# A change to a kernel

A Trainium2 kernel in raw Bass. Each change is traced through the code before it is run; then its result is given, and at the end why.

## The inputs

From the reference program:

~~~python
kernel_name = 'mk_adj_preln_d2_adj_r2_a79ab7'
~~~

The reference program's inputs, by name, type and shape:

~~~text
x: float32 [16, 512, 128]
adj: float32 [512, 512]
L0_gnn_alpha_train: float32 [512]
L0_gnn_w: float32 [128, 128]
L0_gnn_d: float32 [128]
L0_gnn_fc_in_w: float32 [128, 128]
L0_gnn_fc_in_b: float32 [128]
L1_gnn_W: float32 [128, 384]
~~~

## The kernel

This version passes the check below. Parts that the changes do not touch are left out, as marked.

~~~python
import math
from collections import namedtuple
from contextlib import ExitStack
import concourse.bass as bass
# ... lines 5 to 11 stand in the diff
HEADS = 4
HD = D // HEADS
T = N // 128
GB = 4
NG = B // GB
STEPS = 8
DT = 1.0 / STEPS
ROWS = 68
EPS = 1e-5
NEG = -1e30
SCALE = float(HD) ** -0.5
CREDIT = 1
WARM_START = 20
LOOP_BATCHES = 2
def wait(eng, sem, value):
    if isinstance(value, int) and value <= 0:
        return
    eng.wait_ge(sem, value)
def nothing(*_):
    pass
Steps = namedtuple("Steps", "u v z y back tail", defaults=[nothing] * 6)
Programs = namedtuple("Programs", "sync gpsimd scalar vector tensor")
def settle(eng, waits_met):
    eng.sem_inc(waits_met, 1)
def twin(nc, ctx, name, shape):
# ... lines 37 to 46 left out
def split3(eng, psum, pairs, first=True, last=True):
    mm = None
    for n, ((lh, ll), (rh, rl)) in enumerate(pairs):
        eng.matmul(psum, lh, rh, start=(first and n == 0), stop=False)
        eng.matmul(psum, lh, rl, start=False, stop=False)
        mm = eng.matmul(psum, ll, rh, start=False, stop=(last and n == len(pairs) - 1))
# ... lines 53 to 61 left out
def norm_stats(dve, nm, n, src, tiles):
    for t in tiles:
# ... lines 64 to 80 left out
def norm_scale(dve, nm, src, dst, tiles):
    for t in tiles:
        ins = dve.tensor_scalar(dst(t), src(t), nm.mv[:, t, 0:1], nm.std[:, t:t + 1], ALU.subtract, ALU.mult)
# ... lines 84 to 98 left out
def first_norm_load(eng, ln, x, g, b):
    wait(eng, ln.norm.norm_done, GB * g + b - 1)
    eng.dma_start(ln.x_ln[b % 2][:, :, :],
                  batch_of(x, GB * g + b).rearrange("o (p t) d -> p (o t) d", t=T)).then_inc(ln.xl_in[b % 2], 16)
def first_norm_dve(dve, ln, g, b, part):
# ... lines 104 to 109 left out
    elif part == 1:
        norm_var(dve, ln.norm, n)
    elif part == 2:
# ... lines 113 to 118 left out
def first_norm_act(act, ln, g, b):
# ... lines 120 to 124 left out
    act.activation(ln.u0_h[:, b, :, :], ln.u0[:, b, :, :], ACT.Copy).then_inc(ln.u0h_done, 1)
# ... lines 126 to 131 left out
def setup_stage(nc, ctx, sem, x, adj, alpha, w, d, fcw, fcb, wqkv, keep, ln):
    def sb(name, shape, dt=F32):
        return ctx.enter_context(nc.sbuf_tensor(name, shape, dt))
    a_nat = sb("a_nat", [128, T, N])
# ... lines 136 to 144 left out
    p_nat = sb("p_nat", [128, T, N])
    p_h = sb("p_h", [128, T, N], F32R)
    p_l = sb("p_l", [128, T, N], F32R)
# ... lines 148 to 155 left out
    src = sb("src", [128, 3, 3, D])
# ... lines 157 to 159 left out
    s_rows = sb("s_rows", [ROWS, N], F32R)
# ... lines 161 to 200 left out
    def gpsimd(pool):
# ... lines 202 to 229 left out
        for r, at in enumerate((0, 1, 2, 2)):
            cols = f_pad[:, at, r:r + 65:32]
            pool.tensor_scalar(cols, cols, f_b[:, 0:1], None, ALU.add).then_inc(pad_done, 1)
# ... lines 233 to 237 left out
        for k in range(STEPS, -1, -1):
            if STEPS - k in (1, 2, 3, 5):
                pool.wait_ge(q_done, (1, 2, 3, 5).index(STEPS - k) + 1)
# ... lines 241 to 249 left out
    def scalar(act):
# ... lines 251 to 257 left out
        def high_row(t):
            act.wait_ge(p_done, t + 1)
            act.activation(p_h[:, t, :], p_nat[:, t, :], ACT.Copy).then_inc(ph_done, 1)
        def q_copy(n):
            bank, lo, hi = Q_BANKS[n]
            act.wait_ge(q_mm, n + 1)
            act.activation(q_pow[:, lo:hi, :].rearrange("p j e -> p (j e)"), bank, ACT.Copy).then_inc(q_done, 1)
        high_row(0)
        act.wait_ge(wt_mm, 1)
        act.activation(w_t[:, :], ps_w[:, 0:D], ACT.Copy).then_inc(wt_done, 1)
        high_row(1)
        act.wait_ge(d_done, 2)
        act.activation(w_td[:, :], ps_w[:, 0:D], ACT.Copy, scale=d_dt[:, 0:1]).then_inc(wt_done, 1)
# ... lines 271 to 273 left out
        def high_power(k, m):
            act.wait_ge(pow_mm, k * T + m + 1)
            act.activation(keep["pH"][k][:, m, :], bank_p(k, m)[:, :], ACT.Copy).then_inc(pow_h, 1)
# ... lines 277 to 279 left out
        for t in range(T):
            junk = q_bin[:, :, :, :].rearrange("p r i e -> p (r i e)")[:, N * (t % 2):N * (t % 2 + 1)]
            wait(act, sum_done, t - 1)
            act.activation(junk, p_nat[:, t, :], ACT.Copy, accum_out=s_one[:, t:t + 1]).then_inc(sum_done, 1)
        act.wait_ge(sum_done, T)
        act.wait_ge(pick_done, 4)
        for c in pick:
            act.activation(spread(c, 2), three_times(s_one[:, :]), ACT.Copy).then_inc(col_high, 1)
        q_copy(2)
        act.wait_ge(ln.eps_done, 1)
        for n, (k, m) in enumerate(GROUPS):
# ... lines 291 to 295 left out
            elif n // 2 < GB - 1:
                first_norm_act(act, ln, 0, n // 2)
            if n == BIN_AT:
                act.wait_ge(c_mm, 1)
                act.activation(c_rows[:, :], ps_p[0][0:ROWS, 0:3 * D], ACT.Copy).then_inc(c_high, 1)
            if n == SRC_AT:
                act.wait_ge(q_in, 16)
                act.activation(keep["wH"][:, :], w_qkv[:, :], ACT.Copy).then_inc(qw_h, 1)
            if n == SRC_AT + 1:
                for j in range(3):
                    act.wait_ge(r_add, j + 1)
                    act.activation(keep["rH"][:, j, :], src[:, j, :, :].rearrange("p i e -> p (i e)"),
                                   ACT.Copy).then_inc(r_h, 1)
    def scalar_g(act):
        for t in range(T):
            act.wait_ge(g_mm, t + 1)
            act.activation(keep["g"][:, t, :], bank_g(t), ACT.Copy).then_inc(g_done, 1)
    def vector(dve):
# ... lines 314 to 320 left out
        col(dve.tensor_scalar(e_col[:, :], e_col[:, :], 1.0, None, ALU.add))
        col(dve.reciprocal(s_col[:, :], e_col[:, :]))
        col(dve.tensor_scalar(s_col[:, :], s_col[:, :], 0.5 * DT, None, ALU.mult))
        col(dve.tensor_scalar(c_col[:, :], s_col[:, :], -1.0, 1.0 - DT, ALU.mult, ALU.add))
        dve.wait_ge(ident_done, 2)
        def rows(t):
            dve.wait_ge(adj_in[t], 16)
            dst = p_nat[:, t, :].rearrange("p (u q) -> p u q", u=T)
            nat = a_nat[:, t, :].rearrange("p (q u) -> p u q", u=T)
            col(dve.tensor_scalar(dst, nat, s_col[:, t:t + 1], None, ALU.mult))
            diag = p_nat[:, t, t * 128:(t + 1) * 128]
            dve.scalar_tensor_tensor(out=diag, in0=ident[:, :], scalar=c_col[:, t:t + 1], in1=diag,
                                     op0=ALU.mult, op1=ALU.add).then_inc(p_done, 1)
        for t in range(T):
            rows(t)
# ... lines 336 to 341 left out
        def source(j):
# ... lines 343 to 345 left out
            else:
                dve.wait_ge(src_add, 1 + sum(STEPS - i for i in range(1, j)))
            if j in (1, 2, 3, 5):
                dve.wait_ge(q_done, (1, 2, 3, 5).index(j) + 1)
            for k in range(STEPS - j):
                at = src[:, k % 3, k // 3, :]
                dve.scalar_tensor_tensor(out=at, in0=q_pow[:, j, :], scalar=DT * math.comb(k + j, k),
                                         in1=dt_i[:, :] if j == 1 else at, op0=ALU.mult, op1=ALU.add).then_inc(src_add, 1)
# ... lines 354 to 359 left out
        for n, (k, m) in enumerate(GROUPS):
            low(k, m)
            if n == ROWS_AT + 1:
                dve.wait_ge(rs_mm, 1)
                dve.wait_ge(const_done, 6)
                dve.tensor_scalar(s_rows[:, :], ps_w[0:ROWS, :], one[0:ROWS, 0:1], None, ALU.add).then_inc(s_high, 1)
                dve.wait_ge(s_high, 1)
                dve.scalar_tensor_tensor(out=s_rows[32:36, :], in0=ps_w[32:36, :], scalar=one[32:36, 0:1],
                                         in1=s_rows[32:36, :].bitcast(F32), op0=ALU.add,
# ... lines 369 to 378 left out
            if n == SRC_AT:
                dve.wait_ge(src_add, 1 + sum(range(1, STEPS)))
                for j in range(3):
                    dve.wait_ge(r_mm, j + 1)
                    at = src[:, j, :, :].rearrange("p i e -> p (i e)")
                    dve.tensor_tensor(at, ps_c[:, j, 0:3 * D], at, ALU.add).then_inc(r_add, 1)
# ... lines 385 to 387 left out
    def tensor(pe):
# ... lines 389 to 392 left out
        def rows(t):
# ... lines 394 to 402 left out
        rows(0)
        keep_warm(pe, ps_c[:, 2, :], ident, 3)
        rows(1)
        keep_warm(pe, ps_c[:, 2, :], ident, 3)
        rows(2)
        pe.wait_ge(wt_done, 2)
        pe.matmul(Q_BANKS[0][0], w_td[:, :], w_t[:, :], start=True, stop=True).then_inc(q_mm, 1)
        rows(3)
        q_power(1, 1, 1, 2)
        keep_warm(pe, ps_c[:, 2, :], ident, 4)
        def power(k, m):
            if (k, m) != (1, 0):
                pe.wait_ge(pow_l, (k - 1) * T + m + 1)
            rows = slice(m * 128, (m + 1) * 128)
            high, low = keep["pH"][k - 1], keep["pL"][k - 1]
            bank = bank_p(k, m)
            def part(left, right, ready, first=False, last=False):
                for c in range(T):
                    ready(c)
                    mm = pe.matmul(bank[:, :], left[:, c, rows], right[:, c, :],
# ... lines 423 to 439 left out
        def row_sums():
# ... lines 441 to 443 left out
            for part, name in enumerate(("pH", "pL")):
# ... lines 445 to 460 left out
        for n, (k, m) in enumerate(GROUPS):
# ... lines 462 to 484 left out
def ode_stage(nc, ctx, sem, x, adj, x1_dram, qk_dram, v_dram, keep, ln):
    def sb(name, shape, dt=F32):
        return ctx.enter_context(nc.sbuf_tensor(name, shape, dt))
# ... lines 488 to 492 left out
    ht_h = [sb(f"ht_h{i}", [128, N], F32R) for i in range(2)]
    ht_l = [sb(f"ht_l{i}", [128, N], F32R) for i in range(2)]
    qk = [sb(f"qk{i}", [128, 2, N], F32R) for i in range(2)]
    vt, vt_raw = zip(*(twin(nc, ctx, f"vt{i}", [128, N]) for i in range(2)))
    v_nat = sb("v_nat", [128, N])
# ... lines 498 to 500 left out
    ut = sb("ut", [128, 2 * 2 * 3, N], F32R)
    ut_h, ut_l = ([ut[:, 6 * i + 3 * part:6 * i + 3 * part + 3, :] for i in range(2)] for part in range(2))
    v, v_raw = twin(nc, ctx, "v", [128, 3, T, GB, D])
    assert T * GB * D == 4 * N
# ... lines 505 to 528 left out
        sem(n) for n in ("ln2_st", "ln2_var", "ln2_std", "ln2_rs", "ln2_sh"))
# ... lines 530 to 541 left out
    def qk_parts(kind, pair, c):
# ... lines 543 to 545 left out
        return [part[:, 2 + which, :, :].rearrange("p b d -> p (b d)") for part in ((z_h, z_l), (v2_h, v2_l))[pair]]
    SPLIT = [i for i, (kind, _) in enumerate(BACK) if kind in "tqk"]
    VT = [i for i, (kind, _) in enumerate(BACK) if kind == "vt"]
    VN = [i for i, (kind, _) in enumerate(BACK) if kind == "v"]
    def freed(i, pair):
        if i in SPLIT:
            return kl_done, len(SPLIT) * pair + SPLIT.index(i) + 1
        if i in VT:
            return vt_done, len(VT) * pair + VT.index(i) + 1
        return vn_done, len(VN) * pair + VN.index(i) + 1
# ... lines 556 to 568 left out
    def tail_made(item):
        if item in SEQ:
            return k_mm, NB * (PR + 1) - 2 + SEQ.index(item) + 1
        return k_mm, NB * PR + item + 1
    def tail_high(item):
        return kh_done, len(SPLIT) * PR + 2 + HALVES.index(item) + 1
    def tail_low(item):
        return kl_done, len(SPLIT) * PR + 2 + HALVES.index(item) + 1
    def tail_freed(item):
# ... lines 578 to 581 left out
        if item in VN:
            return vn_done, len(VN) * PR + VN.index(item) + 1
        kind, c = item
        return (vt_done, len(VT) * PR + 1 + c + 1) if kind == "vt" else (tv_done, c + 1)
    def tail_bank(item):
        if item in SEQ:
            return SEQ_BANKS[SEQ.index(item) % len(SEQ_BANKS)]
        return HT_BANKS[item[1]] if item in HALVES and item not in EARLY else REST_BANKS[REST.index(item) % len(REST_BANKS)]
# ... lines 590 to 595 left out
    def tail_out_of(item):
# ... lines 597 to 604 left out
        row = 2 * ("q", "k").index(kind)
        return [tail_slab(c)[:, row + part, :] for part in range(2)]
    keep["bank_free"] = [tail_freed(i) for i in (("t", 2), ("k", 3), ("v", 2), ("t", 3), ("vt", 2), ("q", 3), ("vt", 3), ("v", 3))]
    keep["stored"] = [*((s, CREDIT + 16 * 2 * LAST) for s in qk_out), *((s, CREDIT + 32 * 2 * LAST) for s in qk1_out),
                      (v_out, CREDIT + 16 * GB * LAST)]
    keep["saved"] = [*keep["stored"], (x1_out, 16 * GB * LAST), (v_mm, T * B)]
    def group(g, steps, prev=True, following=True):
        def back(pair, lo, hi):
            if prev:
                steps.back(g - 1, pair, lo, hi)
# ... lines 615 to 619 left out
        back(0, 0, 2)
        steps.v(g, GB - 1, following)
        back(0, 2, 8)
        for t in range(T):
            steps.z(g, t)
            if t < 2:
                back(0, 8 + t, 9 + t)
            if t == 2:
                back(1, 0, 2)
        if not last:
            back(1, 2, 8)
        for t in range(T):
            steps.y(g, t)
            if t < 2 and not last:
                back(1, 8 + t, 9 + t)
    def run(eng, steps):
        group(0, steps, prev=False)
        with eng.Fori(1, NG - 1) as g:
# ... lines 638 to 642 left out
    def sync(sp):
# ... lines 644 to 657 left out
        def y_step(g, t):
            if not last_group(g):
                return
            if t == 0:
                wait(sp, ln.u_mm, 3 * B)
                wait(sp, ln.u0l_done, B)
                sp.dma_start(ln.u0[:, :, :, :].rearrange("p b t d -> p b (t d)"),
                             adj.rearrange("(p t) m -> p t m", t=T)).then_inc(keep["adj_in"], 16)
                for s, done in zip((*qk_out, *qk1_out), (16, 16, 32, 32)):
                    wait(sp, s, CREDIT + done * 2 * (LAST - 1))
# ... lines 668 to 671 left out
        def tail():
            def store_qk(b, row, src, done):
                rows = src.shape[1]
                sp.dma_start(batch_of(qk_dram, b)[:, :, row:row + rows, :].rearrange("o p s n -> p (o s) n"),
                             src.bitcast(F32)).then_inc(done, 16)
# ... lines 677 to 680 left out
            for item in [*EARLY, *SEQ]:
                if item in REST:
                    kind, c = BACK[item]
                    b = GB * LAST - 2 + c
                    if kind in ("q", "k"):
# ... lines 686 to 689 left out
                        else:
                            for part, src in enumerate((v2_h, v2_l)):
# ... lines 692 to 700 left out
                if kind in ("q", "k"):
                    row = 2 * ("q", "k").index(kind)
# ... lines 703 to 707 left out
        def back(g, pair, lo, hi):
            for i, (kind, c) in list(enumerate(BACK))[lo:hi]:
                b = 2 * pair + c
                if kind in ("q", "k"):
                    which = 0 if kind == "q" else 1
                    wait(sp, kl_done, len(SPLIT) * (2 * g + pair) + SPLIT.index(i) + 1)
                    if c == 0:
                        dst = batch_of(qk_dram, GB * g + b)[:, :, 2 * which:2 * which + 2, :].rearrange("o p s n -> p (o s) n")
                        sp.dma_start(dst, qk[which][:, :, :].bitcast(F32)).then_inc(qk_out[which], 16)
                    else:
                        for part, src in enumerate(qk_parts(kind, pair, c)):
                            row = 2 * which + part
                            dst = batch_of(qk_dram, GB * g + b)[:, :, row:row + 1, :].rearrange("o p s n -> p (o s n)")
                            sp.dma_start(dst, src.bitcast(F32)).then_inc(qk1_out[which], 16)
                if kind == "v":
                    wait(sp, vn_done, 2 * (2 * g + pair) + c + 1)
                    sp.dma_start(batch_of(v_dram, GB * g + b).rearrange("o p n -> p (o n)"), v_nat[:, :]).then_inc(v_out, 16)
        for s in (*qk_out, *qk1_out, v_out):
            sp.sem_inc(s, CREDIT)
        run(sp, Steps(u=u_step, v=v_step, y=y_step, back=back, tail=tail))
    def gpsimd(pool):
        def v_step(g, b, following):
# ... lines 730 to 736 left out
            pool.tensor_tensor(v[:, 0, :, b, :], v[:, 0, :, b, :], x_res[:, :, :], ALU.add).then_inc(xv_done, 1)
# ... lines 738 to 744 left out
        def tail():
            wait(pool, keep["adj_in"], 16)
            wait(pool, ln.u_mm, 3 * B)
# ... lines 748 to 752 left out
    def scalar(act):
        def u_step(g, b, prev):
            for k in range(3):
# ... lines 756 to 758 left out
                act.activation(ut_h[b % 2][:, k, :], u_bank(b, k)[:, :], ACT.Copy).then_inc(uh_done, 1)
# ... lines 760 to 784 left out
        def tail():
            def high(item):
# ... lines 787 to 791 left out
                elif item[0] == "t":
# ... lines 793 to 798 left out
                act.activation(tail_out_of(item)[0], tail_bank(item)[:, :], ACT.Copy).then_inc(kh_done, 1)
            def rest_vt(i):
# ... lines 801 to 803 left out
                act.activation(vt[c][:, :], tail_bank(i)[:, :], ACT.Copy).then_inc(vt_done, 1)
            def tail_vt(c):
                wait(act, *tail_made(("vt", c)))
                wait(act, *tail_made(LATE[c] if c < 2 else ("v", c - 2)))
                act.activation(vt[c % 2][:, :], tail_bank(("vt", c))[:, :], ACT.Copy).then_inc(vt_done, 1)
            def rest_v(i):
                wait(act, *tail_made(i))
                if BACK[i][1] == 0:
                    wait(act, v_out, CREDIT + 16 * 2 * PR)
                    act.activation(v_nat[:, :], tail_bank(i)[:, :], ACT.Copy).then_inc(vn_done, 1)
                else:
                    wait(act, xv_done, B)
                    act.activation(x_res[:, :, :].rearrange("p t d -> p (t d)"), tail_bank(i)[:, :], ACT.Copy).then_inc(vn_done, 1)
# ... lines 817 to 843 left out
        def v_step(g, b, following):
# ... lines 845 to 853 left out
            act.activation(v2_h[:, :, b, :], v[:, 2, :, b, :], ACT.Copy).then_inc(v2h_done, 1)
        def z_step(g, t):
# ... lines 856 to 861 left out
            act.activation(z_h[:, t, :, :], v[:, 1, t, :, :], ACT.Copy).then_inc(zh_done, 1)
        def back(g, pair, lo, hi):
            pr = 2 * g + pair
            for i, (kind, c) in list(enumerate(BACK))[lo:hi]:
                wait(act, k_mm, NB * pr + i + 1)
                src = BACK_BANKS[i % NK][:, :]
                if kind == "t":
                    if pair:
                        wait(act, k_mm, NB * (pr - 1) + VT[c] + 1)
                    act.activation(ht_h[c][:, :], src, ACT.Copy).then_inc(kh_done, 1)
                elif kind in ("q", "k"):
                    if c == 0:
                        wait(act, qk_out[0 if kind == "q" else 1], CREDIT + 16 * pr)
                    act.activation(qk_parts(kind, pair, c)[0], src, ACT.Copy).then_inc(kh_done, 1)
                elif kind == "vt":
                    if pair:
                        wait(act, k_mm, NB * (pr - 1) + VN[c] + 1)
                    act.activation(vt[c][:, :], src, ACT.Copy).then_inc(vt_done, 1)
                else:
                    wait(act, v_out, CREDIT + 16 * (2 * pr + c))
                    act.activation(v_nat[:, :], src, ACT.Copy).then_inc(vn_done, 1)
        run(act, Steps(u=u_step, v=v_step, back=back, z=z_step, y=y_step, tail=tail))
    def vector(dve):
# ... lines 885 to 912 left out
        def tail():
            def low(item):
                wait(dve, *tail_high(item))
                hi, dst = tail_out_of(item)
                if item not in EARLY and item[0] == "t" and item[1] < 2:
                    wait(dve, *tail_made(VT[item[1]]))
                dve.tensor_tensor(dst, tail_bank(item)[:, :], hi.bitcast(F32), ALU.subtract).then_inc(kl_done, 1)
# ... lines 920 to 948 left out
        def v_step(g, b, following):
            for t in range(T):
# ... lines 951 to 959 left out
                dve.tensor_tensor(v[:, :, t, b, :], ps_v[t % 2][:, 0:3 * D].rearrange("p (j d) -> p j d", j=3),
                                  keep["g"][:, t, :].rearrange("p (j d) -> p j d", j=3), ALU.add).then_inc(v_add, 1)
                if following:
                    first_norm_dve(dve, ln, g + 1, b, t)
        def z_step(g, t):
            wait(dve, z_mm, T * g + t + 1)
            wait(dve, v_add, T * GB * (g + 1))
            dve.tensor_tensor(v[:, 1, t, :, :], ps_z[t % 2][:, :].rearrange("p (b d) -> p b d", b=GB),
                              v[:, 1, t, :, :], ALU.add).then_inc(z_add, 1)
        def y_step(g, t):
            wait(dve, y_mm, T * g + t + 1)
            wait(dve, xv_done, GB * (g + 1))
            dve.tensor_tensor(v[:, 0, t, :, :], ps_z[t % 2][:, :].rearrange("p (b d) -> p b d", b=GB),
                              v[:, 0, t, :, :], ALU.add).then_inc(x1_add, 1)
# ... lines 974 to 976 left out
        def back(g, pair, lo, hi):
            pr = 2 * g + pair
            for i, (kind, c) in list(enumerate(BACK))[lo:hi]:
                if i not in SPLIT:
                    continue
                wait(dve, kh_done, len(SPLIT) * pr + SPLIT.index(i) + 1)
                src = BACK_BANKS[i % NK][:, :]
                if kind == "t":
                    if pair:
                        wait(dve, k_mm, NB * (pr - 1) + VT[c] + 1)
                    dst, high = ht_l[c][:, :], ht_h[c][:, :]
                else:
                    if c == 0:
                        wait(dve, qk_out[0 if kind == "q" else 1], CREDIT + 16 * pr)
                    high, dst = qk_parts(kind, pair, c)
                dve.tensor_tensor(dst, src, high.bitcast(F32), ALU.subtract).then_inc(kl_done, 1)
        run(dve, Steps(u=u_step, v=v_step, back=back, z=z_step, y=y_step, tail=tail))
    def tensor(pe):
# ... lines 995 to 1017 left out
        def v_step(g, b, following):
            nb = GB * g + b
            wait(pe, ul_done, 3 * nb + 3)
            if isinstance(g, int) and (g, b) == (0, 0):
                wait(pe, keep["powers"], 3 * T)
                for s, value in keep["weights"]:
                    wait(pe, s, value)
            for t in range(T):
                wait(pe, v_add, T * nb + t - 1)
                rows = slice(t * 128, (t + 1) * 128)
                split3(pe, ps_v[t % 2][:, 0:3 * D], [((ut_h[b % 2][:, k, rows], ut_l[b % 2][:, k, rows]),
                                                     (keep["rH"][:, k, :], keep["rL"][:, k, :]))
                                                    for k in range(3)]).then_inc(v_mm, 1)
        def cube(g, t, src_h, src_l, high_done, low_done):
            rows = slice(t * 128, (t + 1) * 128)
            high, low = (keep[part][2] for part in ("pH", "pL"))
            for m in range(T):
# ... lines 1035 to 1037 left out
                pe.matmul(ps_z[t % 2][:, :], high[:, m, rows], src, start=(m == 0), stop=False)
                pe.matmul(ps_z[t % 2][:, :], low[:, m, rows], src, start=False, stop=False)
            for m in range(T):
                if t == 0:
                    low_done(m)
                mm = pe.matmul(ps_z[t % 2][:, :], high[:, m, rows], src_l[:, m, :, :].rearrange("p b d -> p (b d)"),
# ... lines 1044 to 1078 left out
        def back(g, pair, lo, hi):
            pr = 2 * g + pair
            for i, (kind, c) in list(enumerate(BACK))[lo:hi]:
# ... lines 1082 to 1084 left out
                elif pair:
                    wait(pe, *freed(max(j for j in range(NB) if j % NK == i), pr - 1))
                if kind == "t":
                    b = 2 * pair + c
# ... lines 1089 to 1091 left out
                elif kind == "v":
# ... lines 1093 to 1101 left out
        def turn(t):
            if t == 0:
                for i in (VT[1], SPLIT[-1]):
                    wait(pe, *freed(i, PR - 1))
                wait(pe, v_add, T * B)
# ... lines 1107 to 1109 left out
        def tail():
# ... lines 1111 to 1119 left out
            def rest(i):
                kind, c = BACK[i]
                n = REST.index(i)
                if n < 2:
                    wait(pe, kl_done, len(SPLIT) * PR + n + 1)
                elif n < 4:
# ... lines 1126 to 1130 left out
            def seq(item):
                n = SEQ.index(item)
# ... lines 1133 to 1149 left out
            turn(1)
            rest(EARLY[1])
            rest(EARLY[2])
            turn(2)
            rest(EARLY[3])
            rest(EARLY[4])
            rest(EARLY[5])
            turn(3)
            for item in SEQ:
                if item in EARLY_SCORES:
                    keep["early_score"](pe, EARLY_SCORES.index(item))
                seq(item)
        run(pe, Steps(u=u_step, v=v_step, back=back, z=z_step, y=y_step, tail=tail))
    return Programs(sync, gpsimd, scalar, vector, tensor)
def load_qk(sp, qk_dram, keep, b, par):
    src = batch_of(qk_dram, b)
    for slot in range(4):
        for st, part in ((keep["q_st"], slot // 2), (keep["k_st"], 2 + slot % 2)):
            sp.dma_start(st[par][HD * slot:HD * (slot + 1), :, :].bitcast(F32),
                         src[:, :, part:part + 1, :].rearrange("o (h e) s n -> e (o s h) n", e=HD)).then_inc(keep["qk_in"][par], 16)
def attention_stage(nc, ctx, sem, x1_dram, qk_dram, v_dram, out, keep):
    def sb(name, shape, dt=F32):
        return ctx.enter_context(nc.sbuf_tensor(name, shape, dt))
    TILES = T * HEADS
# ... lines 1174 to 1182 stand in the diff
        order = [COPY_AT[n] for n in mine]
        assert order == sorted(order) and order[-1] - TILES < order[0]
    PV_AT = {8: 8, 14: 8}
    OCOPY_AT, RECIP_AT = 15, 14
    OT_AT, FIN_AT = 3, 5
    HALF = N // 2
    assert sum(PV_AT.values()) == HEADS * T and all(n % HEADS == 0 for n in PV_AT.values())
    PV_RANGE = [(sum(PV_AT.get(i, 0) for i in range(n)), sum(PV_AT.get(i, 0) for i in range(n + 1))) for n in range(TILES)]
    S_BANKS = 3
    S_BANK = [n % S_BANKS for n in range(TILES - 1)] + [1]
    S_BACK = [next(k for k in range(1, TILES) if S_BANK[n - k] == S_BANK[n]) for n in range(TILES)]
    mask, q_st, k_st = keep["pL"][1][:, :, :].bitcast(F32), keep["q_st"], keep["k_st"]
    s_ring, s_raw = keep["s_ring"], keep["s_raw"]
# ... lines 1196 to 1202 stand in the diff
    x1 = [sb(f"x1_{i}", [128, T * D]) for i in range(2)]
    o_t, o_raw = twin(nc, ctx, "o_t", [128, N])
# ... lines 1205 to 1211 stand in the diff
    ps_t = [ctx.enter_context(nc.psum_tensor(f"ps_t{i}", [128, N], F32)) for i in range(T_BANKS)]
    ps_o = ctx.enter_context(nc.psum_tensor("ps_o", [128, N], F32))
    ps_n = ps_o
    last_bank = [ps_s[1], ps_o]
    ident_r = keep["ident_r"]
    waits_met = sem("waits_met2")
    qk_in, mask_done, tail_out = keep["qk_in"], keep["mask_done"], keep["tail_out"]
    TAIL_STORED = 16 * GB * (1 + 2 + 1)
# ... lines 1220 to 1227 stand in the diff
        sem(n) for n in ("last_pv", "last_copy", "last_turn", "last_div", "last_add", "last_out"))
    LAST_B, LAST_PAR = B - 1, (B - 1) % 2
    def run(eng, batch, tail, overlay=False):
        batch(0, 0)
        if overlay:
            for s, value in keep["stored"]:
                wait(eng, s, value)
        batch(1, 1)
        with eng.Fori(0, (B - 4) // LOOP_BATCHES) as turn:
            for k in range(LOOP_BATCHES):
                batch(turn * LOOP_BATCHES + (2 + k), k % 2)
        batch(B - 2, 0)
        batch(B - 1, 1)
# ... lines 1241 to 1259 stand in the diff
            wait(sp, pv_mm, CREDIT + b - 1)
            sp.dma_start(v_sb[par][:, :, :].rearrange("p t d -> p (t d)"), batch_of(v_dram, b).rearrange("o p n -> p (o n)")).then_inc(v_in[par], 16)
            wait(sp, o_add, CREDIT + b - 1)
            sp.dma_start(x1[par][:, :], batch_of(x1_dram, b).rearrange("o p t d -> p (o t d)")).then_inc(x_in[par], 16)
        def batch(b, par):
            if not (isinstance(b, int) and b in (0, B - 1)):
                wait(sp, s_mm, CREDIT + TILES * b)
                load_qk(sp, qk_dram, keep, b + 1, 1 - par)
            load_vx(b, par)
            if not (isinstance(b, int) and b < 2):
                store(b - 2, par)
        def store(b, par):
            wait(sp, o_add, CREDIT + b + 1)
            sp.dma_start(batch_of(out, b).rearrange("o (p t) d -> p (o t) d", t=T), o_n[par][:, :]).then_inc(o_out[par], 16)
        for s in o_out:
            sp.sem_inc(s, CREDIT)
        for s, value in keep["saved"]:
            wait(sp, s, value)
        batch(0, 0)
        batch(1, 1)
        wait(sp, tail_out, TAIL_STORED)
        with sp.Fori(0, (B - 4) // LOOP_BATCHES) as turn:
            for k in range(LOOP_BATCHES):
                batch(turn * LOOP_BATCHES + (2 + k), k % 2)
        for b in (B - 2, B - 1):
            batch(b, b % 2)
        store(B - 2, 0)
        for half in range(2):
            wait(sp, last_add, half + 1)
            sp.dma_start(batch_of(out, LAST_B).rearrange("o (p t) d -> p (o t) d", t=T)[:, half * T // 2:(half + 1) * T // 2, :],
                         o_n[LAST_PAR][:, half * HALF:(half + 1) * HALF].rearrange("p (t d) -> p t d", d=D)).then_inc(last_out, 16)
        sp.wait_ge(o_out[0], CREDIT + 16 * B // 2)
        sp.wait_ge(o_out[1], CREDIT + 16 * (B // 2 - 1))
        sp.wait_ge(last_out, 32)
    def parity_count(b, par, each):
        if isinstance(b, int):
            return each * (b // 2 + 1)
        assert each % 2 == 0
        return b * (each // 2) + (each // 2) * (2 - par)
    def gpsimd(pool):
        def add(c, cp):
            wait(pool, o_div, CREDIT + c + 1)
            wait(pool, x_in[cp], parity_count(c, cp, 16))
            pool.tensor_tensor(o_n[cp][:, :], o_n[cp][:, :], x1[cp][:, :], ALU.add).then_inc(o_add, 1)
        def batch(b, par):
            if isinstance(b, int) and b == 1:
                for s, value in keep["stored"]:
                    wait(pool, s, value)
            for p in range(FOLDS if started(b, 1) else 0):
# ... lines 1309 to 1340 stand in the diff
                for m, back in tiles_before(n, ACT_TILES):
                    if started(b, back):
                        copy(m, b - back, (par + back) % 2)
                if n == OCOPY_AT and started(b, 1):
                    wait(act, pv_mm, CREDIT + b)
                    wait(act, o_mm, CREDIT + b - 1)
                    act.activation(o_t[:, :], ps_o[:, :], ACT.Copy).then_inc(o_copy, 1)
                wait(act, s_max, TILES * b + n + 1)
                if n == 0:
                    wait(act, rl_done, b - 1)
                total = None if started(b, 1) and n in FOLDED else lsum[par][:, n:n + 1]
                act.activation(s_ring[:, n % RING, :], s_ring[:, n % RING, :], ACT.Exp,
                               bias=low[:, n:n + 1], scale=-1.0, accum_out=total).then_inc(p_done, 1)
        def tail():
            for m in ACT_TILES:
                if COPY_AT[m] >= TILES:
                    copy(m, LAST_B, LAST_PAR)
            wait(act, o_mm, CREDIT + LAST_B)
            for half in range(2):
                wait(act, last_pv, half + 1)
                act.activation(o_t[:, half * HALF:(half + 1) * HALF], ps_s[2 * half][:, 0:HALF], ACT.Copy).then_inc(last_copy, 1)
        act.sem_inc(o_copy, CREDIT)
        run(act, batch, tail, overlay=True)
    def masked_max(dve, n, b):
        wait(dve, s_mm, CREDIT + TILES * b + n + 1)
        wait(dve, t_mm, TILES * b + n - RING + 1)
        if n in FOLDED and started(b, 1):
            wait(dve, half_done, FOLDS * b + (n - RING) // HEADS + 1)
        settle(dve, waits_met)
        dve.tensor_tensor_reduce(s_ring[:, n % RING, :], ps_s[S_BANK[n]][:, :], mask[:, n // HEADS, :],
                                 -SCALE, 3.0e38, ALU.add, ALU.min, low[:, n:n + 1]).then_inc(s_max, 1)
    def early_max(dve, n):
        dve.wait_ge(mask_done, T)
        masked_max(dve, n, 0)
    def score(pe, n, b, par):
        it, h = divmod(n, HEADS)
        if n == 0:
            wait(pe, qk_in[par], parity_count(b, par, 128))
        if not started(b, 1) and n < S_BANKS:
            wait(pe, *keep["bank_free"][n])
        wait(pe, s_max, TILES * b + n - S_BACK[n] + 1)
        pe.matmul(ps_s[S_BANK[n]][:, :], q_st[par][:, h, it * 128:(it + 1) * 128],
                  k_st[par][:, h, :], start=True, stop=True).then_inc(s_mm, 1)
    def early_score(pe, n):
        if n == 0:
            pe.sem_inc(s_mm, CREDIT)
        score(pe, n, 0, 0)
# ... lines 1388 to 1408 stand in the diff
            wait(dve, o_out[cp], CREDIT + parity_count(c, cp, 16) - 16)
            dve.tensor_tensor(o_n[cp][:, :].rearrange("p (a e) -> p a e", e=HD),
                              ps_n[:, :].rearrange("p (a e) -> p a e", e=HD),
                              l_rec[:, :].rearrange("p (a o) -> p a o", o=1).to_broadcast([128, TILES, HD]),
                              ALU.mult).then_inc(o_div, 1)
        def batch(b, par):
            for n in range(TILES):
                for m, back in tiles_before(n, DVE_TILES):
                    if started(b, back):
                        copy(m, b - back, (par + back) % 2)
                if n == RECIP_AT and started(b, 1):
                    recip(b - 1, 1 - par)
                if started(b, 1) or n >= EARLY_TILES:
                    masked_max(dve, n, b)
                if n == FIN_AT and started(b, 2):
                    finish(b - 2, par)
        def tail():
            late = [m for m in DVE_TILES if COPY_AT[m] >= TILES]
            for m in late[:-1]:
                copy(m, LAST_B, LAST_PAR)
            finish(B - 2, 0)
            copy(late[-1], LAST_B, LAST_PAR)
            recip(LAST_B, LAST_PAR)
            wait(dve, rl_done, B)
            wait(dve, o_out[LAST_PAR], CREDIT + 16 * (LAST_B // 2))
            wait(dve, x_in[LAST_PAR], 16 * (LAST_B // 2 + 1))
            for half in range(2):
                cols = slice(half * HALF, (half + 1) * HALF)
                heads = TILES // 2
                wait(dve, last_turn, half + 1)
                dve.tensor_tensor(o_n[LAST_PAR][:, cols].rearrange("p (a e) -> p a e", e=HD),
                                  last_bank[half][:, cols].rearrange("p (a e) -> p a e", e=HD),
                                  l_rec[:, half * heads:(half + 1) * heads].rearrange("p (a o) -> p a o", o=1).to_broadcast([128, heads, HD]),
                                  ALU.mult).then_inc(last_div, 1)
# ... lines 1443 to 1458 stand in the diff
            mm.then_inc(t_mm, 1)
        def turn_out(c):
            wait(pe, o_copy, CREDIT + c + 1)
            for t in range(T):
                mm = turned(pe, ps_n[:, t * 128:(t + 1) * 128], o_raw[:, t * 128:(t + 1) * 128], ident_r)
            mm.then_inc(o_mm, 1)
        def batch(b, par):
            c, cp = b - 1, 1 - par
            for n in range(TILES):
                if started(b, 1) or n >= EARLY_TILES:
                    score(pe, n, b, par)
                if n >= LAG:
                    transposes(n - LAG, b)
                elif started(b, 1):
                    transposes(TILES + n - LAG, c)
                for k in range(*PV_RANGE[n]) if started(b, 1) else ():
                    j, hh = divmod(k, HEADS)
# ... lines 1476 to 1482 stand in the diff
                    mm = pe.matmul(ps_o[cols, :], v_sb[cp][:, j, cols], p_t[cp][:, hh, j, :],
                                   start=(j == 0), stop=(j == T - 1), tile_position=(0, HD * hh))
                    if k == HEADS * T - 1:
                        mm.then_inc(pv_mm, 1)
                if n == OT_AT and started(b, 2):
                    turn_out(b - 2)
        def last_values(half, lo, hi):
            rows = slice(half * HALF, (half + 1) * HALF)
            for j in range(lo, hi):
                for hh in range(HEADS):
                    cols = slice(HD * hh, HD * (hh + 1))
                    mm = pe.matmul(ps_s[2 * half][cols, 0:HALF], v_sb[LAST_PAR][:, j, cols], p_t[LAST_PAR][:, hh, j, rows],
                                   start=(j == 0), stop=(j == T - 1), tile_position=(0, HD * hh))
            if hi == T:
                mm.then_inc(last_pv, 1)
        def tail():
            early = TILES // 2 - 1
            transposes(TILES - LAG, LAST_B)
# ... lines 1501 to 1507 stand in the diff
            for n in range(TILES - LAG + 2, TILES):
# ... lines 1509 to 1515 stand in the diff
                wait(pe, last_copy, half + 1)
                if half:
                    wait(pe, o_div, CREDIT + LAST_B)
                for t in range(half * T // 2, (half + 1) * T // 2):
                    mm = turned(pe, last_bank[half][:, t * 128:(t + 1) * 128], o_raw[:, t * 128:(t + 1) * 128], ident_r)
                mm.then_inc(last_turn, 1)
        pe.sem_inc(pv_mm, CREDIT)
        pe.sem_inc(o_mm, CREDIT)
        run(pe, batch, tail)
    return Programs(sync, gpsimd, scalar, vector, tensor)
def graph_block(nc, x, adj, alpha, w, d, fcw, fcb, wqkv, out):
    x1_dram = nc.dram_tensor("x1_dram", [B, 128, T, D], F32, kind="Internal").ap()
    qk_dram = nc.dram_tensor("qk_dram", [B, 128, 4, N], F32, kind="Internal").ap()
    v_dram = nc.dram_tensor("v_dram", [B, 128, N], F32, kind="Internal").ap()
    keep = {}
    with ExitStack() as outer:
        keep["ident_r"] = outer.enter_context(nc.sbuf_tensor("ident", [128, 128], F32R))
        keep["ident"] = keep["ident_r"][:, :].bitcast(F32)
        keep["pH"] = [outer.enter_context(nc.sbuf_tensor(f"pH{k}", [128, T, N], F32R)) for k in range(3)]
        keep["pL"] = [outer.enter_context(nc.sbuf_tensor(f"pL{k}", [128, T, N], F32R)) for k in range(3)]
        assert HEADS == T
        keep["q_st"], keep["k_st"] = keep["pH"][0::2], keep["pL"][0::2]
        def sem(name):
            return outer.enter_context(nc.semaphore(name))
# ... lines 1540 to 1543 left out
            def sb(name, shape, dt=F32R):
                return kept.enter_context(nc.sbuf_tensor(name, shape, dt))
# ... lines 1546 to 1582 left out
def kernel(**inputs):
# ... lines 1584 to 1592 left out
    args.append(nc.dram_tensor("out_x", (B, N, D), F32, kind="ExternalOutput").ap())
# ... lines 1594 to 1596 left out
~~~

## The check

Each version is built for the chip and then run in the instruction-level simulator with its race detector on. The run must end, and the outputs must be finite and agree with the reference within bounds. A version can fail by a data race, a semaphore race, a deadlock, NaN or inf, wrong values, a read of memory that it has not written, or a refusal by the build. The simulator fills memory that was never written with NaN and refuses most reads of bytes that still belong to an earlier tile.

## Change 1, to the kernel above

~~~diff
--- before.py
+++ after.py
@@ -5,7 +5,6 @@
 from concourse import mybir
 F32 = mybir.dt.float32
 F32R = mybir.dt.float32r
-AXIS = mybir.AxisListType
 ALU = mybir.AluOpType
 ACT = mybir.ActivationFunctionType
 B, N, D = 16, 512, 128
@@ -1174,9 +1173,9 @@
     RING = 8
     LAG = 5
     T_BANKS = 4
-    COPIER = "DDAAADAADADADADA"
-    ACT_TILES = [n for n in range(TILES) if COPIER[n] == "A"]
-    DVE_TILES = [n for n in range(TILES) if COPIER[n] == "D"]
+    COPIER = "DDAAADAADBDADADA"
+    ACT_TILES = [n for n in range(TILES) if COPIER[n] in "AB"]
+    DVE_TILES = [n for n in range(TILES) if COPIER[n] in "DB"]
     COPY_AFTER = [3, 3, 0, 0, 0, 2, 0, 1, 1, 1, 1, 0, 2, 0, 2, 0]
     COPY_AT = [n + LAG + after for n, after in enumerate(COPY_AFTER)]
     for mine in (ACT_TILES, DVE_TILES):
@@ -1196,7 +1195,8 @@
     low = sb("low", [128, TILES])
     FOLDED = [n for n in range(TILES) if n % HEADS < 2]
     FOLDS = len(FOLDED) // 2
-    LEFT = 32
+    QUARTER = N // 4
+    WIDTHS = (32, 16, 8, 4, 2)
     lsum = [sb(f"lsum{i}", [128, TILES]) for i in range(2)]
     l_rec = sb("l_rec", [128, TILES])
     v_sb = [sb(f"v_sb{i}", [128, T, D]) for i in range(2)]
@@ -1205,7 +1205,7 @@
     o_n = [sb(f"o_n{i}", [128, T * D]) for i in range(2)]
     p_t = [sb(f"p_t{i}", [128, HEADS, T, N]) for i in range(2)]
     fold = sb("fold", [128, 2, N // 2])
-    parts = [sb(f"parts{i}", [128, 2 * FOLDS, LEFT]) for i in range(2)]
+    parts = sb("parts", [128, 2 * FOLDS, QUARTER])
     ps_s = [ctx.enter_context(nc.psum_tensor(f"ps_s{i}", [128, N], F32)) for i in (1, 2, 0)]
     ps_s.insert(0, ps_s.pop())
     EARLY_TILES = 2
@@ -1220,8 +1220,8 @@
     v_in = [sem(f"v_in{i}") for i in range(2)]
     x_in = [sem(f"x_in{i}") for i in range(2)]
     s_mm, s_max, p_done, t_mm, t_act, t_dve = (sem(n) for n in ("s_mm", "s_max", "p_done", "t_mm", "t_act", "t_dve"))
-    half_done, quarter_done, eighth_done, parts_done, sums_done = (
-        sem(n) for n in ("half_done", "quarter_done", "eighth_done", "parts_done", "sums_done"))
+    half_done, quarter_done, eighth_done, fold_done, sums_done = (
+        sem(n) for n in ("half_done", "quarter_done", "eighth_done", "fold_done", "sums_done"))
     pv_mm, o_copy, o_mm, rl_done, o_div, o_add = (sem(n) for n in ("pv_mm", "o_copy", "o_mm", "rl_done", "o_div", "o_add"))
     o_out = [sem(f"o_out{i}") for i in range(2)]
     last_pv, last_copy, last_turn, last_div, last_add, last_out = (
@@ -1241,19 +1241,24 @@
         tail()
     def started(b, ago):
         return not (isinstance(b, int) and b < ago)
-    def copied(n, b):
-        if n in ACT_TILES:
-            return t_act, len(ACT_TILES) * b + ACT_TILES.index(n) + 1
-        return t_dve, len(DVE_TILES) * b + DVE_TILES.index(n) + 1
+    def copied(n, b, mine):
+        return t_act if mine is ACT_TILES else t_dve, len(mine) * b + mine.index(n) + 1
+    def wait_copied(pe, n, b):
+        for mine in (ACT_TILES, DVE_TILES):
+            if n in mine:
+                wait(pe, *copied(n, b, mine))
     def tiles_before(n, mine):
         return [(m, COPY_AT[m] // TILES) for m in mine if COPY_AT[m] % TILES == n]
-    def copy_tile(eng, m, b, par):
+    def copy_tile(eng, m, b, par, mine):
         wait(eng, t_mm, TILES * b + m + 1)
         if m in (ACT_TILES[0], DVE_TILES[0]):
             wait(eng, pv_mm, CREDIT + b - 1)
         it, h = divmod(m, HEADS)
         dst = p_t[par][:, h, :, it * 128:(it + 1) * 128]
         src = ps_t[m % T_BANKS][:, :].rearrange("p (j i) -> p j i", j=T)
+        if COPIER[m] == "B":
+            blocks = slice(0, T // 2) if mine is ACT_TILES else slice(T // 2, T)
+            return dst[:, blocks, :], src[:, blocks, :]
         return dst, src
     def sync(sp):
         def load_vx(b, par):
@@ -1309,32 +1314,46 @@
                 row_sums(b, par, p)
                 if p == 1 and started(b, 2):
                     add(b - 2, par)
+            if started(b, 1):
+                last_folds(b, par)
         def row_sums(b, par, p):
             n, k = FOLDED[2 * p], FOLDS * b + p
             pair = s_ring[:, n % RING:n % RING + 2, :]
+            rows = slice(2 * p, 2 * p + 2)
             wait(pool, p_done, TILES * b + n + 2)
-            wait(pool, parts_done, k)
+            wait(pool, quarter_done, k)
             pool.tensor_tensor(fold[:, :, :], pair[:, :, 0:N // 2], pair[:, :, N // 2:N], ALU.add).then_inc(half_done, 1)
             wait(pool, half_done, k + 1)
-            pool.tensor_tensor(fold[:, :, 0:N // 4], fold[:, :, 0:N // 4], fold[:, :, N // 4:N // 2],
+            if p == 0:
+                wait(pool, sums_done, CREDIT + b - 1)
+            pool.tensor_tensor(parts[:, rows, :], fold[:, :, 0:QUARTER], fold[:, :, QUARTER:2 * QUARTER],
                                ALU.add).then_inc(quarter_done, 1)
-            wait(pool, quarter_done, k + 1)
-            pool.tensor_tensor(fold[:, :, 0:N // 8], fold[:, :, 0:N // 8], fold[:, :, N // 8:N // 4],
-                               ALU.add).then_inc(eighth_done, 1)
-            wait(pool, eighth_done, k + 1)
-            if p == 0:
-                wait(pool, sums_done, CREDIT + b - 2)
-            pool.tensor_tensor(parts[par][:, 2 * p:2 * p + 2, :], fold[:, :, 0:LEFT], fold[:, :, LEFT:2 * LEFT],
-                               ALU.add).then_inc(parts_done, 1)
+            if p % 2:
+                rows = slice(2 * p - 2, 2 * p + 2)
+                wait(pool, quarter_done, k + 1)
+                pool.tensor_tensor(parts[:, rows, 0:QUARTER // 2], parts[:, rows, 0:QUARTER // 2],
+                                   parts[:, rows, QUARTER // 2:QUARTER], ALU.add).then_inc(eighth_done, 1)
+        def last_folds(b, par):
+            wait(pool, eighth_done, (FOLDS * b) // 2 + FOLDS // 2)
+            for level, width in enumerate(WIDTHS):
+                wait(pool, fold_done, len(WIDTHS) * b + level)
+                pool.tensor_tensor(parts[:, :, 0:width], parts[:, :, 0:width], parts[:, :, width:2 * width],
+                                   ALU.add).then_inc(fold_done, 1)
+            wait(pool, fold_done, len(WIDTHS) * (b + 1))
+            wait(pool, rl_done, b - 1)
+            pool.tensor_tensor(lsum[par][:, :].rearrange("p (a k) -> p a k", k=HEADS)[:, :, 0:2],
+                               parts[:, :, 0].rearrange("p (a k) -> p a k", k=2),
+                               parts[:, :, 1].rearrange("p (a k) -> p a k", k=2), ALU.add).then_inc(sums_done, 1)
         def tail():
             add(B - 2, 0)
         pool.sem_inc(o_add, CREDIT)
-        for s in (half_done, quarter_done, eighth_done, parts_done):
-            pool.sem_inc(s, FOLDS)
+        for s, credit in ((half_done, FOLDS), (quarter_done, FOLDS), (eighth_done, FOLDS // 2),
+                          (fold_done, len(WIDTHS)), (sums_done, CREDIT)):
+            pool.sem_inc(s, credit)
         run(pool, batch, tail)
     def scalar(act):
         def copy(m, b, par):
-            dst, src = copy_tile(act, m, b, par)
+            dst, src = copy_tile(act, m, b, par, ACT_TILES)
             act.activation(dst, src, ACT.Copy).then_inc(t_act, 1)
         def batch(b, par):
             for n in range(TILES):
@@ -1388,21 +1407,13 @@
     keep["early_max"], keep["early_score"] = early_max, early_score
     def vector(dve):
         def copy(m, b, par):
-            dst, src = copy_tile(dve, m, b, par)
+            dst, src = copy_tile(dve, m, b, par, DVE_TILES)
             dve.tensor_copy(dst, src).then_inc(t_dve, 1)
         def recip(c, cp):
-            if started(c, 1):
-                fold_rest(c, cp)
+            wait(dve, sums_done, CREDIT + c)
             wait(dve, p_done, TILES * (c + 1))
             wait(dve, o_div, CREDIT + c)
             dve.reciprocal(l_rec[:, :], lsum[cp][:, :]).then_inc(rl_done, 1)
-        def fold_rest(c, cp):
-            wait(dve, parts_done, FOLDS * (c + 1))
-            wait(dve, rl_done, c)
-            dve.tensor_reduce(lsum[cp][:, :].rearrange("p (a k) -> p a k", k=HEADS)[:, :, 0:2],
-                              parts[cp][:, :, :].rearrange("p (a k) e -> p a k e", k=2),
-                              AXIS.X, ALU.add).then_inc(sums_done, 1)
-            wait(dve, sums_done, CREDIT + c)
         def finish(c, cp):
             wait(dve, rl_done, c + 1)
             wait(dve, o_mm, CREDIT + c + 1)
@@ -1443,16 +1454,16 @@
                 wait(dve, last_div, half + 1)
                 dve.tensor_tensor(o_n[LAST_PAR][:, cols], o_n[LAST_PAR][:, cols], x1[LAST_PAR][:, cols], ALU.add).then_inc(last_add, 1)
         dve.sem_inc(o_div, CREDIT)
-        dve.sem_inc(sums_done, CREDIT)
         run(dve, batch, tail, overlay=True)
     def tensor(pe):
         def transposes(n, b):
             wait(pe, p_done, TILES * b + n + 1)
             if isinstance(b, int) and b == 0 and n < T_BANKS:
-                s, value = keep["bank_free"][S_BANKS + n]
+                wait(pe, *keep["bank_free"][S_BANKS + n])
+            elif n >= T_BANKS:
+                wait_copied(pe, n - T_BANKS, b)
             else:
-                s, value = copied(n - T_BANKS, b) if n >= T_BANKS else copied(n - T_BANKS + TILES, b - 1)
-            wait(pe, s, value)
+                wait_copied(pe, n - T_BANKS + TILES, b - 1)
             for j in range(T):
                 mm = turned(pe, ps_t[n % T_BANKS][:, j * 128:(j + 1) * 128],
                             s_raw[:, n % RING, j * 128:(j + 1) * 128], ident_r)
@@ -1476,7 +1487,7 @@
                     if k == 0:
                         wait(pe, *keep["bank_free"][S_BANKS + T_BANKS])
                         for m in (ACT_TILES[-1], DVE_TILES[-1]):
-                            wait(pe, *copied(m, c))
+                            wait_copied(pe, m, c)
                         wait(pe, v_in[cp], parity_count(c, cp, 16))
                         wait(pe, o_div, CREDIT + c)
                     cols = slice(HD * hh, HD * (hh + 1))
@@ -1501,7 +1512,7 @@
             turn_out(B - 2)
             transposes(TILES - LAG + 1, LAST_B)
             for mine in (ACT_TILES, DVE_TILES):
-                wait(pe, *copied(max(m for m in mine if m <= early), LAST_B))
+                wait(pe, *copied(max(m for m in mine if m <= early), LAST_B, mine))
             wait(pe, v_in[LAST_PAR], 16 * (LAST_B // 2 + 1))
             wait(pe, s_max, TILES * LAST_B + 13)
             last_values(0, 0, T // 2)
@@ -1509,7 +1520,7 @@
                 transposes(n, LAST_B)
             last_values(0, T // 2, T)
             for m in (ACT_TILES[-1], DVE_TILES[-1]):
-                wait(pe, *copied(m, LAST_B))
+                wait_copied(pe, m, LAST_B)
             wait(pe, s_max, TILES * B)
             last_values(1, 0, T)
             for half in range(2):
~~~

### Trace

1. Hunks in order.
 - `AXIS` is removed.
 - `COPIER[9]` goes from "A" to "B"; the tile lists use `in "AB"` and `in "DB"`.
 - `LEFT` gives way to `QUARTER = 128` and `WIDTHS`.
 - `parts` becomes one [128, 8, 128] buffer.
 - `parts_done` gives way to `fold_done`.
 - `copied` takes `mine`; `wait_copied` is new; `copy_tile` splits a "B" tile.
 - GpSimd: `row_sums` is shortened, `last_folds` is new, the credits change, and `sums_done` moves to GpSimd.
 - DVE: `fold_rest` and its credit are removed, and `recip` waits on `sums_done`.
 - PE: four wait sites change. Banks touched: `ps_t[0..3]`.

2. Tile lists. ACT stays 2,3,4,6,7,9,11,13,15 (nine). DVE becomes 0,1,5,8,9,10,12,14 (eight). `COPY_AT` for DVE is 8,9,12,14,15,16,19,21, which is sorted, and 21-16=5 < 8. For ACT it is 7,8,9,11,13,15,16,18,20, with 4 < 7. Both assertions hold.

3. Copy counts. `len(mine) * b + mine.index(n) + 1` gives DVE tile 14 of batch 0 the value 8 and tile 0 of batch 1 the value 9. Each engine increments once per own tile, so the counts fit. `transposes(13, b)` rewrites `ps_t[1]` after `wait_copied(pe, 9, b)`, which waits `t_act` at 9b+6 and `t_dve` at 8b+5. Does PV read tile 9 before both halves land? At k=0 it waits for tiles 15 and 14, the last on each engine, so both halves are in. In the tail `max(m <= 7)` gives 7 and 5, which covers the tiles of `it` 0 and 1; tile 9 is not read there. The second half waits for 15 and 14.

4. Destination of tile 9. `dst[:, blocks, :]` is blocks 0:2 for ACT and 2:4 for DVE, disjoint in SBUF. Reuse of `p_t[par]` is guarded on each engine by its first tile's wait on `pv_mm`.

5. Source of tile 9. 9 % 4 = 1, so both engines read `ps_t[1]`, one 2 KiB bank of 512 fp32 over 128 partitions. ACT reads columns 0:256 and DVE 256:512. Does anything order the two reads? Both run `wait(eng, t_mm, TILES * b + m + 1)`, i.e. 10 for batch 0. ACT reaches its copy at n=15 and DVE at n=15 as well. ACT's copy waits for no `t_dve`, and DVE's for no `t_act`. None of the later waits is placed between these two copies. The order is open, and overlap is likely.

6. Is reading with reading harmless? The Trainium skill's page "PSUM — Partial Sum Buffer" states that ScalarE and VectorE accesses to one bank and quadrant at once raise PSUM_COLLISION, reads against reads included, even at disjoint columns, and colliding reads return wrong data. Before the change each `ps_t` tile had a single copier. In the ODE stage's `back`, where both engines read one bank, the DVE waits `kh_done` from ACT first. The new pair has no such wait. This is a bank conflict as the page defines one.

7. GpSimd counts. FOLDS is 4. `half_done` and `quarter_done` start at 4. Batch 1, p=0: k=4; `quarter_done` 4 is met by the credit, `half_done` 5 by the fold, and `sums_done` CREDIT+0=1 by its credit. p=1 waits `quarter_done` 6, then halves rows 0:4; p=3 halves rows 4:8. `eighth_done` goes 2 to 4, and `last_folds` waits 4//2+2 = 4. Batch 2 waits 6, batch 15 waits 32 = 2+2*15. The expression `(FOLDS * b) // 2` is applied to a loop value in the Fori; whether the builder lowers it is not visible in the printed lines.

8. Fold widths. The quarter gives 128 columns, the eighth 64; then 32, 16, 8, 4, 2, and the final add of columns 0 and 1. `fold_done` starts at 5; batch 1 waits 5,6,7,8,9 then 10; batch 15 ends at 80. Each in-place level waits for the level before it, also across Q7 cores. The views `[128, 4, 2]` match on the three operands: row 2p+k maps to column 4p+k, as `FOLDED` lists them.

9. Reuse. `fold` is rewritten after `quarter_done` k, its last reader. `parts` is rewritten after `sums_done` CREDIT+b-1, the final read in the batch before. `lsum[par]` is written after `rl_done` b-1, i.e. `recip(b-2)`. ACT writes other columns of it (n % 4 >= 2), so the bytes are disjoint.

10. Removed waits. `fold_rest` took `parts_done`, `rl_done` and its own `sums_done`. Now `recip(c)` waits `sums_done` CREDIT+c: 1 for c=0 (credit), 16 for c=15. The write to `lsum` needs `p_done` through `row_sums`, and the ACT columns need `p_done` 16(c+1), which is kept.

11. Cycle question: `recip(b-1)` at n=14 of batch b needs `last_folds(b-1)`. GpSimd issues it before its batch b, and it needs `rl_done` b-2 from DVE batch b-1. The `add(b-3)` ahead of it needs `finish(b-3)` at n=5 of batch b-1. `masked_max` at n=8 needs only p=0 of batch b. No cycle. In the tail GpSimd finishes `last_folds(15)` before `add(14)`, and `recip(15)` waits on the former only.

12. Space. `parts` goes from 2 KiB to 4 KiB as the last SBUF tensor printed, so no other attention buffer moves. The first write at b=1 follows `keep["stored"]` and `p_done` 18. What the ODE stage keeps under the extra 2 KiB depends on sizes in left-out lines.

13. Weighing. The sums rewrite closes on counts, reuse and order. The fault found is the unordered pair of reads of `ps_t[1]` by ScalarE and VectorE, met first in batch 0 at n=15. Doubt remains over whether the check treats two reads of disjoint columns as a conflict; if it does not, the values would come out right. The forecast is a bank conflict reported as a race.

Verdict before the run: it fails with a data race (chance of passing: 42 in 100).

### Result

The version failed with a data race.

~~~text
PsumBankConflict: PSUM bank conflict (core 0): Activation READ(ps_t1) and the earlier DVE READ(ps_t1) both use PSUM bank 4, partitions 0-31, and nothing orders them: the earlier instruction is DVE instruction #663 and engine Activation is only synchronized with DVE instructions through #662.
Prior Instruction I-3562 : DVE TensorCopy wait:S[t_mm]>=10 out=[dt.float32@p_t0_set+3328:[[8192, 128], [512, 2], [1, 128]]] in=[dt.float32@ps_t1_set+256:[[512, 128], [1, 256]]]  update:S[t_dve]++1
Current Instruction I-1967 : ACT Activation wait:S[t_mm]>=10 out=[dt.float32@p_t0_set+2304:[[8192, 128], [512, 2], [1, 128]]] in=[dt.float32@ps_t1_set:[[512, 128], [1, 256]], 0, 1, 0] func=ActivationFunctionType.Copy  update:S[t_act]++1
~~~

## Trying a fix

Step 5 found this: tile 9 gives DVE #663 and the Activation copy the same `t_mm` >= 10 on `ps_t1`, bank 4. This repair orders the two halves: ACT waits for DVE's `t_dve` count, 8b+5, 5 in batch 0.

~~~diff
--- before.py
+++ after.py
@@ -1355,4 +1355,6 @@
         def copy(m, b, par):
             dst, src = copy_tile(act, m, b, par, ACT_TILES)
+            if COPIER[m] == "B":
+                wait(act, *copied(m, b, DVE_TILES))
             act.activation(dst, src, ACT.Copy).then_inc(t_act, 1)
         def batch(b, par):
~~~

DVE tile 9 is its fifth copy per batch, so 8b+5 orders its read of `ps_t1` before ACT's. No cycle arises: DVE reaches that copy after `masked_max` 14 and `recip(b-1)`, neither of which needs ACT's copy of tile 9. The PE already waits for both halves. The remaining risk is a fault hidden behind batch 0, chiefly the larger `parts` over ODE tensors or the new fold counts, which recount correctly. Chance of passing: 85 in 100.

The patched version passed the check.

The run confirms that ordering the two halves by `t_dve` is enough, as simulated and not on a chip. The patch cures the fault. It gives up the overlap of the two halves of tile 9: ACT starts on columns 0:256 after DVE has finished with 256:512. The division of the work and the new folds stay. `COPIER` has one "B", so no other tile needs the wait.

## Why change 1 failed

The rule that decides the case is that ScalarE and VectorE may not use one PSUM bank and quadrant unordered, reads and disjoint columns included. It comes from the check's message and from the Trainium skill's page "PSUM — Partial Sum Buffer". Before the change, "A" at this place of `COPIER` gave the tile one reader. A chip could be harmed too: the page reports status 1004 and wrong data for simultaneous reads. Whether these two would overlap in time was not run.

The trace in hindsight. The forecast was right: step 5 found the pair and step 6 supplied the rule. One detail is false, in step 11: "it needs `rl_done` b-2 from DVE batch b-1". That count is reached by `recip(b-3)`, which DVE issues in batch b-2; the no-cycle finding survives, since that is earlier. The result settles step 13's doubt: the check does flag two reads of disjoint columns. The patched version keeps the folds, `(FOLDS * b) // 2` in the loop and the larger `parts`, and it passes, so the doubts of steps 7 and 12 showed no fault in this check.

To carry over. When one PSUM tile's evacuation is split between ScalarE and VectorE, check that a semaphore orders the two reads or that they use different banks or quadrants; disjoint columns and a shared wait on the producer are not enough.
